# A change to a kernel

A Trainium2 kernel in Tile for eight cores. Each change is traced through the code before it is run; then its result is given, and at the end why.

## The inputs

From the reference program:

~~~python
kernel_name = 'mk_adaln_d2_jaxref_r4_4881b5'
~~~

The reference program's inputs, by name, type and shape, before any split over the cores:

~~~text
L0_attn_query: bfloat16 [4, 1024, 256]
L0_attn_Wq: bfloat16 [256, 256]
L0_attn_bq: bfloat16 [256]
L0_attn_Wk: bfloat16 [256, 256]
L0_attn_bk: bfloat16 [256]
L0_attn_Wv: bfloat16 [256, 256]
L0_attn_bv: bfloat16 [256]
L0_attn_Wo: bfloat16 [256, 256]
L0_attn_bo: bfloat16 [256]
L0_attn_conv_w: bfloat16 [16, 16, 3]
L0_attn_conv_b: bfloat16 [16]
L0_ffn_W_fc: bfloat16 [1024, 256]
L0_ffn_W_proj: bfloat16 [256, 1024]
L0_c: bfloat16 [4, 256]
L0_wmod: bfloat16 [256, 1536]
L1_attn_Wq: bfloat16 [256, 256]
L1_attn_bq: bfloat16 [256]
L1_attn_Wk: bfloat16 [256, 256]
L1_attn_bk: bfloat16 [256]
L1_attn_Wv: bfloat16 [256, 256]
L1_attn_bv: bfloat16 [256]
L1_attn_Wu: bfloat16 [256, 256]
L1_attn_bu: bfloat16 [256]
L1_attn_Wo: bfloat16 [256, 256]
L1_attn_bo: bfloat16 [256]
L1_attn_scale: bfloat16 [256]
L1_ffn_Wg: bfloat16 [256, 8]
L1_ffn_W1: bfloat16 [8, 256, 512]
L1_ffn_W2: bfloat16 [8, 256, 512]
L1_ffn_W3: bfloat16 [8, 512, 256]
L1_c: bfloat16 [4, 256]
L1_wmod: bfloat16 [256, 1536]
~~~

## The kernel

This version passes the check below. Parts that the changes do not touch are left out, as marked.

~~~python
import numpy as np
from concourse import mybir
import concourse.bass as bass
from concourse.masks import make_identity
F32 = mybir.dt.float32
F16 = mybir.dt.float16
BF = mybir.dt.bfloat16
FR = mybir.dt.float32r
A = mybir.ActivationFunctionType
O = mybir.AluOpType
AX = mybir.AxisListType.X
THETA = None
def _spike_count(y):
    mem, s = 0.0, 0
    for _ in range(5):
        r = 1.0 if mem > 1.0 else 0.0
        mem = 0.9 * mem + y - r
        s += mem > 1.0
    return s
def _thresholds():
    th = []
    for j in range(1, 6):
        lo, hi = 0.0, 4.0
        for _ in range(80):
            mid = 0.5 * (lo + hi)
            if _spike_count(mid) >= j:
                hi = mid
            else:
                lo = mid
        th.append(lo)
    return th
def input_shard_spec():
    b = ("core_a", "core_b")
    return {
        "L0_attn_query": (b, None, None),
        "L0_c": (b, None),
        "L1_c": (b, None),
        "L0_attn_conv_w": ("hbm", None, None),
    }
def kernel(tc, ins, outs):
    nc = tc.nc
    out = outs[0]
    pe, act, dve, pool, sp = nc.tensor, nc.scalar, nc.vector, nc.gpsimd, nc.sync
    pid = nc.partition_id()
    hf = pid % 2
# ... lines 46 to 49 left out
    with (
        tc.sbuf_pool(name="const", bufs=1) as cp,
        tc.sbuf_pool(name="main", bufs=1) as mp,
        tc.sbuf_pool(name="work", bufs=2) as wp,
    ):
        _body(tc, nc, ins, outs[0], pid, hf, flag_dram, cp, mp, wp)
def _body(tc, nc, ins, out, pid, hf, flag_dram, cp, mp, wp):
    pe, act, dve, pool, sp = nc.tensor, nc.scalar, nc.vector, nc.gpsimd, nc.sync
    x_in = ins["L0_attn_query"]
    orecv = cp.tile([128, 8, 512], BF, name="orecv")
    srecv = cp.tile([128, 8, 256], BF, name="srecv")
    yrecv = [cp.tile([128, 8, 512], BF, name="yrecv%d" % i) for i in range(2)]
    kcm = tc.sbuf_pool(name="attk", bufs=1)
    kp = kcm.__enter__()
    scm = tc.sbuf_pool(name="stage0", bufs=1)
    s0 = scm.__enter__()
    xt = mp.tile([128, 8, 256], BF, name="xt")
    sp.dma_start(out=xt[:, 0:4, :], in_=x_in[0, bass.ds(hf * 512, 512), :].rearrange("(j p) e -> p j e", p=128))
    sp.dma_start(out=xt[:, 4:8, :], in_=x_in[0, bass.ds(512 - hf * 512, 512), :].rearrange("(j p) e -> p j e", p=128))
    def load(name, shape, src, eng=sp, dtype=BF, pool_=cp):
        t = pool_.tile(shape, dtype, name=name)
        eng.dma_start(out=t[:], in_=src)
        return t
    def stash(dst, src, eng=sp):
        eng.dma_start(out=dst, in_=src)
        return dst
    def part(t, lo_, a):
        return lambda f: t[:].rearrange("p r f -> p (r f)")[:, lo_ : lo_ + a * f].rearrange("p (a f) -> p a f", a=a)
    c0 = load("c0", [128, 2], ins["L0_c"][0].rearrange("(a p) -> p a", p=128), act)
    wm0a = stash(part(orecv, 0, 2)(512), ins["L0_wmod"][:, 0:512].rearrange("(a p) f -> p a f", p=128), act)
    wk = load("wk", [128, 2, 256], ins["L0_attn_Wk"][:, :].rearrange("(a p) f -> p a f", p=128), act, pool_=s0)
    wq = load("wq", [128, 2, 256], ins["L0_attn_Wq"][:, :].rearrange("(a p) f -> p a f", p=128), act, pool_=s0)
    cw = load("cw", [16, 8, 3], ins["L0_attn_conv_w"][:, :, :].rearrange("o h t -> h o t"))
    flg = cp.tile([128, 4], F32, name="flg")
    sp.dma_start(out=flg[:], in_=flag_dram[bass.ds(pid, 1), :].broadcast_to([128, 4]))
    bk0 = load("bk0", [128, 2], ins["L0_attn_bk"][:].rearrange("(a p) -> p a", p=128))
    bq0 = load("bq0", [128, 2], ins["L0_attn_bq"][:].rearrange("(a p) -> p a", p=128))
    wv = s0.tile([128, 2, 256], BF, name="wv")
    bv0 = cp.tile([128, 2], BF, name="bv0")
    for i in range(2):
        rows = bass.ds(hf * 128 if i == 0 else 128 - hf * 128, 128)
        sp.dma_start(out=wv[:, i, :], in_=ins["L0_attn_Wv"][rows, :])
        sp.dma_start(out=bv0[:, i : i + 1], in_=ins["L0_attn_bv"][rows].rearrange("(p a) -> p a", a=1))
    wm0b = stash(part(orecv, 1024, 2)(1024), ins["L0_wmod"][:, 512:1536].rearrange("(a p) f -> p a f", p=128))
    bo0 = load("bo0", [1, 256], ins["L0_attn_bo"][:].rearrange("(a p) -> a p", a=1))
    wo = cp.tile([128, 2, 256], BF, name="wo")
    wo_src = ins["L0_attn_Wo"]
    sp.dma_start(out=wo[:, :, 0:128], in_=wo_src[:, bass.ds(hf * 128, 128)].rearrange("(a p) f -> p a f", p=128))
    sp.dma_start(out=wo[:, :, 128:256], in_=wo_src[:, bass.ds(128 - hf * 128, 128)].rearrange("(a p) f -> p a f", p=128))
    wfc = stash(part(yrecv[0], 0, 8)(256), ins["L0_ffn_W_fc"][:, :].rearrange("(a p) f -> p a f", p=128))
    wpj = stash(part(yrecv[0], 2048, 2)(1024), ins["L0_ffn_W_proj"][:, :].rearrange("(a p) f -> p a f", p=128))
    c1 = load("c1", [128, 2], ins["L1_c"][0].rearrange("(a p) -> p a", p=128))
    bq1 = load("bq1", [128, 2], ins["L1_attn_bq"][:].rearrange("(a p) -> p a", p=128))
    bk1 = load("bk1", [128, 2], ins["L1_attn_bk"][:].rearrange("(a p) -> p a", p=128))
    sc1 = load("sc1", [128, 2], ins["L1_attn_scale"][:].rearrange("(a p) -> p a", p=128))
    bvu1 = cp.tile([1, 512], BF, name="bvu1")
    sp.dma_start(out=bvu1[:, 0:256], in_=ins["L1_attn_bv"][:].rearrange("(a p) -> a p", a=1))
    sp.dma_start(out=bvu1[:, 256:512], in_=ins["L1_attn_bu"][:].rearrange("(a p) -> a p", a=1))
    bo1 = load("bo1", [1, 256], ins["L1_attn_bo"][:].rearrange("(a p) -> a p", a=1))
    wg = load("wg", [128, 2, 8], ins["L1_ffn_Wg"][:, :].rearrange("(a p) f -> p a f", p=128))
    mw1 = cp.tile([128, 8, 2, 512], BF, name="mw1")
    mw2 = cp.tile([128, 8, 2, 512], BF, name="mw2")
    for h in range(2):
        e = slice(4 * h, 4 * h + 4)
        sp.dma_start(out=mw1[:, e], in_=ins["L1_ffn_W1"][e].rearrange("x (a p) f -> p x a f", p=128))
        sp.dma_start(out=mw2[:, e], in_=ins["L1_ffn_W2"][e].rearrange("x (a p) f -> p x a f", p=128))
    QT = kp.tile([128, 2, 1024], FR, name="QT")
    Kp = kp.tile([128, 2, 2, 514], F32, name="Kp")
    V = kp.tile([128, 8, 8, 17], F16, name="V")
    xT = s0.tile([128, 2, 1024], BF, name="xT")
    rbc = s0.tile([128, 1024], F32, name="rbc")
    wt = cp.tile([128, 2, 24], F32, name="wt")
    wfcT = cp.tile([128, 2, 1024], BF, name="wfcT")
    wpjT = cp.tile([128, 8, 256], BF, name="wpjT")
    woTg = cp.tile([128, 2, 256], F16, name="woTg")
    l1T = {n: cp.tile([128, 2, 256], BF, name="l1T" + n) for n in ("Wq", "Wk")}
    l1vuT = cp.tile([128, 2, 512], BF, name="l1vuT")
    l1oT = cp.tile([128, 2, 256], F16, name="l1oT")
    sched = tc.manual_schedule()
    sched.__enter__()
    id32 = cp.tile([128, 128], F32, name="id32")
    id16 = cp.tile([128, 128], F16, name="id16")
    idb = cp.tile([128, 128], BF, name="idb")
    make_identity(nc, id32[:])
    dve.tensor_copy(idb[:], id32[:])
    dve.tensor_copy(id16[:], id32[:])
    phalf = cp.tile([128, 8], F32, name="phalf")
    pool.memset(phalf[:], -0.5)
    sel = cp.tile([16, 256], BF, name="sel")
    pool.memset(sel[:], 1.0)
    pool.affine_select(out=sel[:], in_=sel[:], pattern=[[1, 256]], compare_op=O.is_ge, fill=0.0, base=0, channel_multiplier=-16)
    pool.affine_select(out=sel[:], in_=sel[:], pattern=[[-1, 256]], compare_op=O.is_ge, fill=0.0, base=15, channel_multiplier=16)
    ones_row = cp.tile([1, 128], F16, name="ones_row")
    pool.memset(ones_row[:], 1.0)
    pool.memset(V[:], 1.0)
    cmask = cp.tile([128, 128], F32, name="cmask")
    pool.memset(cmask[:], 1.0)
    pool.affine_select(out=cmask[:], in_=cmask[:], pattern=[[1, 128]], compare_op=O.is_ge, fill=0.0, base=0, channel_multiplier=-1)
    bmask = cp.tile([128, 4, 32], F32, name="bmask")
    pool.memset(bmask[:], 1.0)
    pool.affine_select(out=bmask[:], in_=bmask[:], pattern=[[-32, 4], [0, 32]], compare_op=O.is_ge, fill=0.0, base=0, channel_multiplier=1)
    pool.affine_select(out=bmask[:], in_=bmask[:], pattern=[[32, 4], [0, 32]], compare_op=O.is_ge, fill=0.0, base=31, channel_multiplier=-1)
    def rstd_of(var_ap, n, tag):
        v = wp.tile([128, 8], F32, name="rv_" + tag, tag="rv")
        r = wp.tile([128, 8], F32, name="rr_" + tag, tag="rr", bufs=4)
        pool.tensor_scalar(v[:, :n], var_ap, 1e-5, 1.0, op0=O.add, op1=O.mult)
        pool.tensor_tensor(r[:, :n], v[:, :n], phalf[:, :n], op=O.pow)
        return r
    def stats(src, mv):
        st = wp.tile([128, 6], F32, name="bst", tag="bst", bufs=4)
        dve.bn_stats(st[:], src)
        dve.bn_aggr(mv, st[:])
    def vcopy(d, s):
        dve.tensor_copy(d, s)
    def acopy(d, s):
        act.activation(d, s, A.Copy)
    def silu_col(c, tag):
        t = cp.tile([128, 2], F32, name="sct" + tag)
        cf = cp.tile([128, 2], F32, name="scf" + tag)
        s = cp.tile([128, 2], F32, name="scs" + tag)
        s2 = cp.tile([128, 2, 2], F16, name="scp" + tag)
        act.activation(t[:], c[:], A.Tanh, scale=0.5)
        dve.tensor_scalar(cf[:], c[:], 0.5, None, op0=O.mult)
        dve.scalar_tensor_tensor(s[:], t[:], 1.0, cf[:], op0=O.add, op1=O.mult)
        dve.tensor_copy(s2[:, 0, :], s[:])
        dve.tensor_tensor(s2[:, 1, :], s[:], s2[:, 0, :], op=O.subtract)
        return s2
    def columns(ps, s2, wsl, vs, tag):
        n = 2 * len(vs)
        for i, v in enumerate(vs):
            for hh in range(2):
                for k in range(2):
                    pe.matmul(ps[:, 2 * i + hh : 2 * i + hh + 1], lhsT=wsl(v)[:, k, hh * 128 : hh * 128 + 128],
                              rhs=s2[:, 0, k : k + 1], start=k == 0, stop=k == 1)
        cols = cp.tile([128, n], F32, name="cols" + tag)
        dve.tensor_copy(cols[:], ps[:, 0:n])
        for i in range(1, len(vs), 2):
            dve.tensor_scalar(cols[:, 2 * i : 2 * i + 2], ps[:, 2 * i : 2 * i + 2], 1.0, None, op0=O.add)
        return cols
    def gates(ps, s2, wsl, tag, scratch):
        for g_, v in enumerate((2, 5)):
# ... lines 191 to 195 left out
        g = cp.tile([128, 512], F32, name="gate" + tag)
        ab = scratch.tile([128, 512], F32, name="gab" + tag, tag="gab", bufs=1)
        act.activation(ab[:], ps[:], A.Abs, scale=2.0)
        dve.tensor_scalar(g[:], ps[:], 0.0, 0.5, op0=O.is_ge, op1=O.subtract)
        dve.scalar_tensor_tensor(g[:], ab[:], 0.5, g[:], op0=O.max, op1=O.mult)
        return g
    pcm = tc.psum_pool(name="ps0", bufs=2)
    pp = pcm.__enter__()
    def transpose_x(n):
        ps = pp.tile([128, 2, 4, 128], BF, name="trx", tag="trw")
        for k in range(2):
            for jj in range(4):
                pe.transpose(ps[:, k, jj, :], xt[:, 4 * n + jj, k * 128 : k * 128 + 128], idb[:])
        acopy(xT[:, :, n * 512 : n * 512 + 512], ps[:].rearrange("p k j f -> p k (j f)"))
    mv = cp.tile([128, 8, 2], F32, name="mv0")
    r = cp.tile([128, 8], F32, name="r0")
    r2 = cp.tile([128, 2, 8], F16, name="r2")
    def x_stats(n):
        js = slice(4 * n, 4 * n + 4)
        for j in range(4 * n, 4 * n + 4):
            stats(xt[:, j, :], mv[:, j, :])
        pool.tensor_scalar(r[:, js], mv[:, js, 1], 1e-5, 1.0, op0=O.add, op1=O.mult)
        pool.tensor_tensor(r[:, js], r[:, js], phalf[:, js], op=O.pow)
    def r_split(n):
        js = slice(4 * n, 4 * n + 4)
        dve.tensor_copy(r2[:, 0, js], r[:, js])
        dve.tensor_tensor(r2[:, 1, js], r[:, js], r2[:, 0, js], op=O.subtract)
    def r_row(n):
        pr = pp.tile([128, 512], F32, name="pr", tag="prj")
        for j in range(4):
            for z_ in range(2):
                jj = 4 * n + j
                pe.matmul(pr[:, j * 128 : j * 128 + 128], lhsT=r2[:, z_, jj : jj + 1].to_broadcast([128, 128]), rhs=id16[:], start=z_ == 0, stop=z_ == 1)
        acopy(rbc[:, n * 512 : n * 512 + 512], pr[:])
    rs = cp.tile([128, 2, 3, 2], F32, name="rs")
    nmean = cp.tile([128, 3, 2], F32, name="nmean")
    prow = pp.tile([128, 512], F32, name="prow", tag="prow", bufs=1)
    def shift(i, w, a):
        junk = s0.tile([128, 256], BF, name="wjunk", tag="wjunk", bufs=2)
        dve.scalar_tensor_tensor(junk[:], prow[:, 0:256], 1.0, w[:, a, :], op0=O.mult, op1=O.mult, accum_out=rs[:, 1, i, a : a + 1])
    def scaled(i, w, a):
        wf = s0.tile([128, 256], F32, name="wf", tag="wf", bufs=4)
        dve.scalar_tensor_tensor(wf[:], prow[:, 256:512], 1.0, w[:, a, :], op0=O.add, op1=O.mult, accum_out=rs[:, 0, i, a : a + 1])
        dve.tensor_scalar(nmean[:, i, a : a + 1], rs[:, 0, i, a : a + 1], -1.0 / 256.0, None, op0=O.mult)
        return wf
    def part_hi(i, a, wf):
        h = s0.tile([128, 256], F16, name="wh", tag="wh", bufs=4)
        act.activation(h[:], wf[:], A.Identity, bias=nmean[:, i, a : a + 1])
        return h
    def part_lo(i, a, wf, h):
        l = s0.tile([128, 256], F16, name="wl", tag="wl", bufs=4)
        dve.scalar_tensor_tensor(l[:], wf[:], nmean[:, i, a : a + 1], h[:], op0=O.add, op1=O.subtract)
        return l
    def weight_parts(i, w):
        wf = [scaled(i, w, a) for a in range(2)]
        h = [part_hi(i, a, wf[a]) for a in range(2)]
        l = [part_lo(i, a, wf[a], h[a]) for a in range(2)]
        return h, l
    def weight_T(i, parts):
        ts = []
        for z_ in range(2):
            t = s0.tile([128, 2, 256], F16, name="wT%d%d" % (i, z_))
            ps = pp.tile([128, 2, 2, 128], F16, name="trq", tag="trw")
            for a in range(2):
                for k in range(2):
                    pe.transpose(ps[:, k, a, :], parts[z_][a][:, k * 128 : k * 128 + 128], id16[:])
            (vcopy if z_ else acopy)(t[:].rearrange("p k (a f) -> p (k a) f", a=2), ps[:].rearrange("p k a f -> p (k a) f"))
            ts.append(t)
        return ts
    def project(w, m, n):
        ps = pp.tile([128, 512], F32, name="prj", tag="prj")
        i = 0
        for z_ in range(2):
            for k in range(2):
                pe.matmul(ps[:], lhsT=w[z_][:, k, m * 128 : m * 128 + 128], rhs=xT[:, k, n * 512 : n * 512 + 512], start=i == 0, stop=i == 3)
                i += 1
        return ps
    def k_out(m, n):
        ps = project(wkT, m, n)
        dve.tensor_tensor(Kp[:, m, n, 1:513], ps[:], rbc[:, n * 512 : n * 512 + 512], op=O.mult)
    def k_pads(m):
        for n, col, src, f, c in ((0, 0, (1, 512), 0, 0), (1, 513, (0, 1), 0, 0), (0, 513, (1, 1), 1, 1), (1, 0, (0, 512), 1, 1)):
            act.activation(Kp[:, m, n, col : col + 1], Kp[:, m, src[0], src[1] : src[1] + 1], A.Identity, scale=flg[:, f : f + 1], bias=padc[:, c, m : m + 1])
    def q_scale(m, n):
        ps = project(wqT, m, n)
        qf = s0.tile([128, 512], F32, name="qf", tag="qf", bufs=2)
        dve.tensor_tensor(qf[:], ps[:], rbc[:, n * 512 : n * 512 + 512], op=O.mult)
        act.activation(QT[:, m, n * 512 : n * 512 + 512], qf[:], A.Identity, scale=0.25, bias=bq[:, m : m + 1])
    Kc = {}
    def conv_steps(o, m, eng):
        if m == 0:
            Kc[o] = kp.tile([128, 2, 1024], FR, name="kc", tag="kc", bufs=4)
        taps = [Kp[:, m, :, t : t + 512] for t in range(3)]
        w = [wt[:, m, 3 * o + t : 3 * o + t + 1] for t in range(3)]
        dst = Kc[o][:, m, :].rearrange("p (s f) -> p s f", s=2)
        if eng is dve:
            a = kp.tile([128, 2, 512], F32, name="cva", tag="cva", bufs=2)
            first = (lambda: act.activation(a[:], taps[1], A.Copy, scale=w[1])) if o == 0 else (lambda: dve.tensor_scalar(a[:], taps[1], w[1], None, op0=O.mult))
            return [
                first,
                lambda: dve.scalar_tensor_tensor(a[:], taps[0], w[0], a[:], op0=O.mult, op1=O.add),
                lambda: dve.scalar_tensor_tensor(dst, taps[2], w[2], a[:], op0=O.mult, op1=O.add),
            ]
        a = kp.tile([128, 2, 512], F32, name="cpa", tag="cpa", bufs=1)
        b = kp.tile([128, 2, 512], F32, name="cpb", tag="cpb", bufs=1)
        return [
            lambda: pool.tensor_scalar(a[:], taps[0], w[0], 0.0, op0=O.mult, op1=O.add),
            lambda: pool.tensor_scalar(b[:], taps[1], w[1], 0.0, op0=O.mult, op1=O.add),
            lambda: pool.tensor_tensor(a[:], a[:], b[:], op=O.add),
            lambda: pool.tensor_scalar(b[:], taps[2], w[2], 0.0, op0=O.mult, op1=O.add),
            lambda: pool.tensor_tensor(dst, a[:], b[:], op=O.add),
        ]
    def conv(o, m, eng):
        for f in conv_steps(o, m, eng):
            f()
    s_0 = silu_col(c0, "0")
    x_stats(0)
    transpose_x(0)
    for k in range(2):
        pe.matmul(prow[:], lhsT=s_0[:, 0, k : k + 1].to_broadcast([128, 128]), rhs=wm0a[:, k, :], start=k == 0, stop=k == 1)
    transpose_x(1)
    kparts = weight_parts(1, wk)
    x_stats(1)
    wkT = weight_T(1, kparts)
    for a in range(2):
        shift(1, wk, a)
    bk = cp.tile([128, 2], F32, name="bk")
    dve.tensor_tensor(bk[:], rs[:, 1, 1, :], bk0[:], op=O.add)
    padc = cp.tile([128, 2, 2], F32, name="padc")
    dve.tensor_scalar(padc[:, 0, :], bk[:], flg[:, 2:3], None, op0=O.mult)
    dve.tensor_scalar(padc[:, 1, :], bk[:], flg[:, 0:1], -1.0, op0=O.mult, op1=O.mult)
    pw = pp.tile([128, 2, 24], F32, name="pw", tag="small", bufs=1)
    for m in range(2):
        pe.matmul(pw[:, m, :], lhsT=sel[:, m * 128 : m * 128 + 128], rhs=cw[:].rearrange("h o t -> h (o t)"), start=True, stop=True)
    r_split(0)
    r_row(0)
    r_split(1)
    r_row(1)
    dve.tensor_copy(wt[:], pw[:])
    k_out(0, 0)
    k_out(0, 1)
    k_pads(0)
    qparts = weight_parts(0, wq)
    c00 = conv_steps(0, 0, dve)
    c01 = conv_steps(0, 1, dve)
    c00[0]()
    k_out(1, 0)
    k_out(1, 1)
    k_pads(1)
    c00[1]()
    c01[0]()
    c00[2]()
    wqT = weight_T(0, qparts)
    for a in range(2):
        shift(0, wq, a)
    bq = cp.tile([128, 2], F32, name="bq")
    dve.tensor_tensor(bq[:], rs[:, 1, 0, :], bq0[:], op=O.add)
    dve.tensor_scalar(bq[:], bq[:], 0.25, None, op0=O.mult)
    q_scale(0, 1)
    q_scale(1, 1)
    c01[1]()
    c01[2]()
    wvT = s0.tile([128, 2, 128], F16, name="wvT")
    wf = scaled(2, wv, 0)
    vh = part_hi(2, 0, wf)
    psv = pp.tile([128, 2, 128], F16, name="trv", tag="trw")
    for k in range(2):
        pe.transpose(psv[:, k, :], vh[:, k * 128 : k * 128 + 128], id16[:])
    acopy(wvT[:], psv[:])
    for j2 in range(4):
        ps = pp.tile([128, 2, 128], F32, name="prv", tag="prj")
        for jj in range(2):
            j = 2 * j2 + jj
            for k in range(2):
                pe.matmul(ps[:, jj, :], lhsT=xT[:, k, j * 128 : j * 128 + 128], rhs=wvT[:, k, :], start=k == 0, stop=k == 1)
            act.activation(V[:, j, :, 0:16], ps[:, jj, :].rearrange("p (o d) -> p o d", o=8), A.Copy, scale=r[:, j : j + 1])
    q_scale(0, 0)
    q_scale(1, 0)
    for a in range(2):
        shift(2, wv, a)
    cv = cp.tile([128, 2], F32, name="cv")
    dve.tensor_tensor(cv[:], rs[:, 1, 2, :], bv0[:], op=O.add)
    pcm.__exit__(None, None, None)
    scm.__exit__(None, None, None)
    Oo = mp.tile([128, 4, 8, 16], F16, name="Oo")
    Own = mp.tile([128, 4, 8, 16], F16, name="Own")
    ORDER = [4, 5, 6, 7, 0, 1, 2, 3]
    units = [(o, q) for o in range(8) for q in ORDER]
    w0 = lambda v: wm0b[:, :, v * 256 - 512 : v * 256 - 256]
    late = {}
    with (
        tc.psum_pool(name="psS", bufs=3, reuse_waits="tile") as pS,
        tc.psum_pool(name="psT", bufs=1, reuse_waits="tile") as pT,
        tc.psum_pool(name="psO", bufs=1, reuse_waits="tile") as pO,
        tc.sbuf_pool(name="att", bufs=3, reuse_waits="tile") as ap,
    ):
        P, PT, OP = {}, {}, {}
        Obank = pO.tile([128, 2, 8, 17], F32, name="Obank")
        def scores(i):
            o, q = units[i]
            S = pS.tile([128, 1024], F32, name="S", tag="S")
            for m in range(2):
                for n in range(2):
                    pe.matmul(S[:, n * 512 : n * 512 + 512], lhsT=QT[:, m, q * 128 : q * 128 + 128], rhs=Kc[o][:, m, n * 512 : n * 512 + 512], start=m == 0, stop=m == 1)
            nm = ap.tile([128, 1], F32, name="nm", tag="nm", bufs=4)
            dve.tensor_reduce(nm[:], S[:], axis=AX, op=O.max, negate=True)
            return S, nm
        def expo(i, S, nm):
            P[i] = ap.tile([128, 1024], F16, name="P", tag="P", bufs=4)
            act.activation(P[i][:], S[:], A.Exp, bias=nm[:])
        def transp(i):
            ps = pT.tile([128, 1024], F16, name="pt", tag="pt")
            for kb in range(8):
                pe.transpose(ps[:, kb * 128 : kb * 128 + 128], P[i][:, kb * 128 : kb * 128 + 128], id16[:])
            PT[i] = ap.tile([128, 1024], F16, name="PT", tag="PT")
            if i % 2:
                dve.tensor_copy(PT[i][:], ps[:])
            else:
                act.activation(PT[i][:], ps[:], A.Copy)
            del P[i]
        def av(i):
            o, q = units[i]
            for kb in range(8):
                pe.matmul(Obank[:, o % 2, q, :], lhsT=PT[i][:, kb * 128 : kb * 128 + 128], rhs=V[:, kb, o, :], start=kb == 0, stop=kb == 7)
            del PT[i]
        def norm_o(i):
            o, q = units[i]
            if q in (7, 3):
                g = 4 if q == 7 else 0
                rc = ap.tile([128, 4], F32, name="rc", tag="rc")
                dve.reciprocal(rc[:], Obank[:, o % 2, g : g + 4, 16])
                dst = Oo if q == 7 else Own
                dve.tensor_tensor(dst[:, :, o, :], Obank[:, o % 2, g : g + 4, 0:16], rc[:].unsqueeze(2).to_broadcast([128, 4, 16]), op=O.mult)
        def side_w(dsts, blocks, copy):
            ps = pT.tile([128, 8, 128], BF, name="ptw", tag="pt")
            for i, b in enumerate(blocks):
                pe.transpose(ps[:, i, :], b, idb[:])
            copy(dsts, ps)
        def side_gate():
            late["gate0"] = gates(pT.tile([128, 512], F32, name="ptg", tag="pt"), s_0, w0, "0", ap)
        def side_cols():
            late["cols0"] = columns(pT.tile([128, 8], F32, name="ptc", tag="pt"), s_0, w0, (3, 4), "0")
        def side_wo():
            def out_(d, ps):
                for k in range(2):
                    dve.tensor_tensor(woTg[:, k, :], ps[:, 2 * k : 2 * k + 2, :].rearrange("p a f -> p (a f)"), late["gate0"][:, 0:256], op=O.mult)
            side_w(None, [wo[:, a, k * 128 : k * 128 + 128] for k in range(2) for a in range(2)], out_)
            late["gbo"] = cp.tile([1, 256], F16, name="gbo")
            dve.tensor_tensor(late["gbo"][:], bo0[:], late["gate0"][0:1, 0:256], op=O.mult)
        def side_fc(k, copy):
            side_w(wfcT[:, k, :].rearrange("p (a f) -> p a f", a=8), [wfc[:, a, k * 128 : k * 128 + 128] for a in range(8)], lambda d, ps: copy(d, ps[:]))
        def side_pj(a, copy):
            side_w(wpjT[:, :, a * 128 : a * 128 + 128], [wpj[:, a, f * 128 : f * 128 + 128] for f in range(8)], lambda d, ps: copy(d, ps[:]))
        side = {6: side_gate, 9: side_cols, 12: side_wo, 15: lambda: side_fc(0, acopy), 18: lambda: side_fc(1, vcopy), 21: lambda: side_pj(0, acopy), 24: lambda: side_pj(1, vcopy)}
        for o in (1, 2, 3):
            for m in range(2):
                conv(o, m, pool)
        n = len(units)
        for i in range(n + 3):
# ... lines 455 to 458 left out
            if i in (13, 20, 28):
                for m in range(2):
                    conv({13: 5, 20: 6, 28: 7}[i], m, pool)
            if i == 34:
                cc_cm = tc.collective(replica_groups=[list(range(8))], shared_outs=[orecv[:], srecv[:], yrecv[0][:], yrecv[1][:]], sems=4)
                cc = cc_cm.__enter__()
            sc = scores(i) if i < n else None
            if 0 <= i - 3 < n:
                av(i - 3)
                norm_o(i - 3)
            if 0 <= i - 2 < n:
                transp(i - 2)
            if sc:
                expo(i, *sc)
            if i in side:
                side[i]()
            if i - 3 == n - 5:
                cc.remote_dma_broadcast_einops(orecv[:], Oo[:].rearrange("p j o d -> p (j o d)").bitcast(BF), remote_sem=cc.sems[0], repeat="R p f -> S p R f")
                cc.wait_inc(cc.sems[0], 16, acquire=[orecv[:]])
    sched.__exit__(None, None, None)
    cols0, gate0, gbo = late["cols0"], late["gate0"], late["gbo"]
    kcm.__exit__(None, None, None)
    lcm = tc.sbuf_pool(name="late", bufs=1, reuse_waits="tile")
    mp = lcm.__enter__()
    l1w = {n: mp.tile([128, 2, 256], BF, name="l1" + n) for n in ("Wk", "Wq", "Wv", "Wu", "Wo")}
    wm1 = mp.tile([128, 2, 1536], BF, name="wm1")
    sp.dma_start(out=wm1[:], in_=ins["L1_wmod"][:, :].rearrange("(a p) f -> p a f", p=128))
    for n, t in l1w.items():
        sp.dma_start(out=t[:], in_=ins["L1_attn_" + n][:, :].rearrange("(a p) f -> p a f", p=128))
    mw3 = mp.tile([128, 8, 4, 256], BF, name="mw3")
    for h in range(2):
        e = slice(4 * h, 4 * h + 4)
        sp.dma_start(out=mw3[:, e], in_=ins["L1_ffn_W3"][e].rearrange("x (a p) f -> p x a f", p=128))
    fcm = tc.sbuf_pool(name="ffn", bufs=2, reuse_waits="tile")
    wp = fcm.__enter__()
    x1 = mp.tile([128, 4, 256], F32, name="x1")
    x2 = mp.tile([128, 4, 256], F32, name="x2")
    x3 = mp.tile([128, 4, 256], F32, name="x3")
    theta = _thresholds()
    def norm_T(pp, x, cols, ci, dst, tag):
        for j in range(4):
            m_ = wp.tile([128, 2], F32, name="mv" + tag, tag="mvn", bufs=4)
            stats(x[:, j, :], m_[:])
            r = rstd_of(m_[:, 1:2], 1, tag + str(j))
            xn_ = wp.tile([128, 256], F16, name="xn" + tag, tag="xnn", bufs=4)
            dve.tensor_scalar(xn_[:], x[:, j, :], m_[:, 0:1], r[:, 0:1], op0=O.subtract, op1=O.mult)
            pt = pp.tile([128, 2, 128], F16, name="ptn" + tag, tag="ptn")
            for k in range(2):
                pe.transpose(pt[:, k, :], xn_[:, k * 128 : k * 128 + 128], id16[:])
            for k in range(2):
                act.activation(dst[:, k, j * 128 : j * 128 + 128], pt[:, k, :], A.Identity, scale=cols[:, ci + 2 + k : ci + 3 + k], bias=cols[:, ci + k : ci + k + 1])
    with tc.psum_pool(name="ps2", bufs=2) as pp:
        orot = mp.tile([128, 512], F16, name="orot")
        peer = orecv[:].rearrange("p (b h) f -> p b h f", h=2)
        dve.tensor_copy(orot[:].bitcast(BF), peer[:, bass.ds(pid // 2, 1), bass.ds(1 - hf, 1), :].rearrange("p a b f -> p (a b f)"))
        OT = mp.tile([128, 2, 512], F16, name="OT")
        for j in range(4):
            pt = pp.tile([128, 2, 128], F16, name="pto", tag="ptn")
            pe.transpose(pt[:, 0, :], Own[:, j].rearrange("p o d -> p (o d)"), id16[:])
            pe.transpose(pt[:, 1, :], orot[:, j * 128 : j * 128 + 128], id16[:])
            for k in range(2):
                act.activation(OT[:, k, j * 128 : j * 128 + 128], pt[:, k, :], A.Identity, bias=cv[:, k : k + 1])
            px = pp.tile([128, 256], F32, name="px", tag="px")
            for k in range(2):
                pe.matmul(px[:], lhsT=OT[:, k, j * 128 : j * 128 + 128], rhs=woTg[:, k, :], start=k == 0, stop=False)
            pe.matmul(px[:], lhsT=ones_row[:], rhs=gbo[:], start=False, stop=True)
            dve.tensor_tensor(x1[:, j, :], px[:], xt[:, j, :], op=O.add)
        h2 = mp.tile([128, 2, 512], F16, name="h2")
        norm_T(pp, x1, cols0, 0, h2, "a")
        hid = wp.tile([128, 8, 512], BF, name="hid", bufs=1)
        for f in range(8):
            ph = pp.tile([128, 512], F32, name="ph", tag="ph")
            for k in range(2):
                pe.matmul(ph[:], lhsT=wfcT[:, k, f * 128 : f * 128 + 128], rhs=h2[:, k, :], start=k == 0, stop=k == 1)
            rl = wp.tile([128, 512], F16, name="rl", tag="rl", bufs=3)
            act.activation(rl[:], ph[:], A.Relu)
            dve.tensor_tensor(hid[:, f, :], rl[:], rl[:], op=O.mult)
        gb5 = cp.tile([128, 256], F32, name="gb5")
        dve.tensor_scalar(gb5[:], gate0[:, 256:512], 0.2, None, op0=O.mult)
        for j in range(4):
            py = pp.tile([128, 256], F32, name="py", tag="px")
            for f in range(8):
                pe.matmul(py[:], lhsT=hid[:, f, j * 128 : j * 128 + 128], rhs=wpjT[:, f, :], start=f == 0, stop=f == 7)
            cnt = wp.tile([128, 256], BF, name="cnt", tag="cnt")
            dve.tensor_scalar(cnt[:], py[:], theta[0], None, op0=O.is_gt)
            for t in theta[1:]:
                dve.scalar_tensor_tensor(cnt[:], py[:], t, cnt[:], op0=O.is_gt, op1=O.add)
            sg = wp.tile([128, 256], F32, name="sg", tag="sg")
            dve.tensor_tensor(sg[:], cnt[:], gb5[:], op=O.mult)
            dve.tensor_tensor(x2[:, j, :], sg[:], x1[:, j, :], op=O.add)
        def transw(dst, blocks, copy):
            ps = pp.tile([128, 8, 128], BF, name="trw", tag="ptn")
            for i, b in enumerate(blocks):
                pe.transpose(ps[:, i, :], b, idb[:])
            if copy:
                copy(dst, ps[:, 0 : len(blocks), :])
            return ps
# ... lines 556 to 561 left out
        cols1 = columns(pp.tile([128, 8], F32, name="pc1", tag="px"), s_1, w1, (0, 1, 3, 4), "1")
        gate1 = gates(pp.tile([128, 512], F32, name="pg1", tag="ph"), s_1, w1, "1", wp)
        pso = transw(None, [l1w["Wo"][:, a, k * 128 : k * 128 + 128] for k in range(2) for a in range(2)], None)
        sc1f = cp.tile([128, 2], F32, name="sc1f")
# ... lines 566 to 568 left out
        gbo1 = cp.tile([1, 256], F16, name="gbo1")
        dve.tensor_tensor(gbo1[:], bo1[:], gate1[0:1, 0:256], op=O.mult)
        bqf = cp.tile([128, 4], F32, name="bqf")
        bqm = cp.tile([128, 4], F32, name="bqm")
# ... lines 573 to 575 left out
        h3 = mp.tile([128, 2, 512], F16, name="h3")
# ... lines 577 to 580 left out
    q1 = wp.tile([128, 2, 512], F16, name="q1", bufs=1)
    k1 = wp.tile([128, 2, 512], F16, name="k1", bufs=1)
    kn = wp.tile([128, 4, 256], F16, name="kn", bufs=1)
    vu = wp.tile([128, 4, 512], F16, name="vu", bufs=1)
    St = wp.tile([128, 4, 2, 128], BF, name="St", bufs=1)
# ... lines 586 to 589 left out
    ):
        for i, (w, dst) in enumerate(((l1T["Wk"], k1), (l1T["Wq"], q1))):
            bi = 2 if i == 0 else 0
            for m in range(2):
                ps = pp.tile([128, 512], F32, name="pqk", tag="b")
                for k in range(2):
                    pe.matmul(ps[:], lhsT=w[:, k, m * 128 : m * 128 + 128], rhs=h3[:, k, :], start=k == 0, stop=k == 1)
                e = wp.tile([128, 512], F32, name="eluE", tag="eluE")
                a = wp.tile([128, 512], F32, name="eluA", tag="eluA")
# ... lines 599 to 601 left out
        for j in range(4):
            ps = pp.tile([128, 512], F32, name="pvu", tag="b")
# ... lines 604 to 607 left out
        for j in range(4):
            pt = pp.tile([128, 2, 128], F16, name="ptk", tag="b")
# ... lines 610 to 612 left out
        Sps = [pS.tile([128, 128], F32, name="S%d" % m) for m in range(2)]
# ... lines 614 to 620 left out
        Rm = wp.tile([128, 2, 128], BF, name="Rm", bufs=1)
        first = srecv[:].rearrange("p (b h) f -> p b h f", h=2)[:, :, 0, :]
        dve.tensor_scalar(Rm[:].rearrange("p m f -> p (m f)"), first[:, bass.ds(pid // 2, 1), :].rearrange("p a f -> p (a f)"), flg[:, 0:1], None, op0=O.mult)
        z = wp.tile([128, 4, 256], F16, name="z", bufs=1)
        ET = {}
        for cpair in range(2):
            eps = [pE.tile([128, 4, 128], F32, name="e%d" % hl, tag="e%d" % hl) for hl in range(4)]
# ... lines 628 to 633 left out
            for hl in range(4):
                t = wp.tile([128, 4, 128], BF, name="et", tag="et", bufs=8)
                dve.tensor_tensor(t[:], eps[hl][:], cmask[:].unsqueeze(1).to_broadcast([128, 4, 128]), op=O.mult)
                ET[cpair, hl] = t
        for j in range(4):
            po = pp.tile([128, 256], F32, name="po", tag="b")
# ... lines 640 to 651 left out
            sq = wp.tile([128, 256], BF, name="sq", tag="sq")
            ss = wp.tile([128, 2], F32, name="ss", tag="ss", bufs=4)
            act.activation(sq[:], po[:], A.Square, accum_out=ss[:, 0:1])
            rm = wp.tile([128, 2], F32, name="rm", tag="rm", bufs=4)
            pool.tensor_scalar(ss[:, 1:2], ss[:, 0:1], 1.0 / 256.0, 0.0, op0=O.mult, op1=O.add)
            half = wp.tile([128, 1], F32, name="half", tag="half", bufs=4)
# ... lines 658 to 662 left out
        zT = wp.tile([128, 2, 512], F16, name="zT", bufs=1)
        for j in range(4):
            pt = pp.tile([128, 2, 128], F16, name="ptz", tag="b")
# ... lines 666 to 668 left out
            px = pp.tile([128, 256], F32, name="px3", tag="b")
# ... lines 670 to 676 left out
    h4 = mp.tile([128, 2, 512], F16, name="h4")
    acc = mp.tile([128, 4, 256], F32, name="acc")
# ... lines 679 to 682 left out
    ):
        norm_T(pG, x3, cols1, 4, h4, "c")
        comb = mp.tile([128, 4, 8], F32, name="comb")
        pl = pG.tile([128, 4, 8], F32, name="pl", tag="ptn")
# ... lines 687 to 689 left out
        lg = mp.tile([128, 4, 8], F32, name="lg")
        dve.tensor_copy(lg[:], pl[:])
        top = mp.tile([128, 4, 8], F32, name="top")
        for j in range(4):
            dve.max(top[:, j, :], lg[:, j, :])
        wd = mp.tile([128, 4, 2], F32, name="wd")
# ... lines 696 to 699 left out
        cm = mp.tile([128, 2, 4, 8], F32, name="cm")
# ... lines 701 to 704 left out
        for e in range(8):
            g = wp.tile([128, 4, 512], F16, name="moeg", tag="moeg")
            for f in range(4):
                pa = pH.tile([128, 512], F32, name="pa", tag="pa")
                pb = pH.tile([128, 512], F32, name="pbm", tag="pb")
# ... lines 710 to 713 left out
                s = wp.tile([128, 512], F16, name="sil", tag="sil", bufs=3)
                act.activation(s[:], pa[:], A.Silu)
                dve.tensor_tensor(g[:, f, :], pb[:], s[:], op=O.mult)
            for j in range(4):
                py = pY.tile([128, 256], F32, name="pym", tag="py")
# ... lines 719 to 724 left out
        ys = mp.tile([128, 4, 256], BF, name="ys")
        for g2 in range(2):
            for j in (2 * g2, 2 * g2 + 1):
                t = wp.tile([128, 256], F32, name="fin", tag="fin")
# ... lines 729 to 741 left out
~~~

## The check

Each version is built for the chip and then run in the instruction-level simulator with its race detector on. The run must end, and the outputs must be finite and agree with the reference within bounds. A version can fail by a data race, a semaphore race, a deadlock, NaN or inf, wrong values, a read of memory that it has not written, or a refusal by the build. The simulator fills memory that was never written with NaN and refuses most reads of bytes that still belong to an earlier tile. Tile gives a tile its slot at its first write; tiles of one tag take their slots in the order in which the code first writes them, while other ready work may be reordered; a deadlock over slots is found when the kernel is built. The race detector takes semaphore waits and drains, with what follows from them, as order. Queue order serves between TensorE's matmuls and transposes, except in the row-tile case below; on another engine it does not order a compute instruction's write after an earlier compute instruction's read, whatever the distance. It also counts as data races, when nothing orders them, two engines on one PSUM bank and 32-partition quadrant, reads included; two matmuls from different row tiles of one tiling mode into one bank and quadrant; and two Pool instructions in which different Q7 cores both read or both write the same 16 partitions, the cores being counted from each operand's start partition. A wait on an engine's compute instruction covers its earlier compute instructions. Most reads of SBUF or PSUM bytes last written under another tensor's name are refused, padding included.

## Change 1, to the kernel above

~~~diff
--- before.py
+++ after.py
@@ -78,7 +78,7 @@
     c0 = load("c0", [128, 2], ins["L0_c"][0].rearrange("(a p) -> p a", p=128), act)
     wm0a = stash(part(orecv, 0, 2)(512), ins["L0_wmod"][:, 0:512].rearrange("(a p) f -> p a f", p=128), act)
     wk = load("wk", [128, 2, 256], ins["L0_attn_Wk"][:, :].rearrange("(a p) f -> p a f", p=128), act, pool_=s0)
-    wq = load("wq", [128, 2, 256], ins["L0_attn_Wq"][:, :].rearrange("(a p) f -> p a f", p=128), act, pool_=s0)
+    wq = load("wq", [128, 2, 256], ins["L0_attn_Wq"][:, :].rearrange("(a p) f -> p a f", p=128), sp, pool_=s0)
     cw = load("cw", [16, 8, 3], ins["L0_attn_conv_w"][:, :, :].rearrange("o h t -> h o t"))
     flg = cp.tile([128, 4], F32, name="flg")
     sp.dma_start(out=flg[:], in_=flag_dram[bass.ds(pid, 1), :].broadcast_to([128, 4]))
@@ -98,10 +98,6 @@
     sp.dma_start(out=wo[:, :, 128:256], in_=wo_src[:, bass.ds(128 - hf * 128, 128)].rearrange("(a p) f -> p a f", p=128))
     wfc = stash(part(yrecv[0], 0, 8)(256), ins["L0_ffn_W_fc"][:, :].rearrange("(a p) f -> p a f", p=128))
     wpj = stash(part(yrecv[0], 2048, 2)(1024), ins["L0_ffn_W_proj"][:, :].rearrange("(a p) f -> p a f", p=128))
-    c1 = load("c1", [128, 2], ins["L1_c"][0].rearrange("(a p) -> p a", p=128))
-    bq1 = load("bq1", [128, 2], ins["L1_attn_bq"][:].rearrange("(a p) -> p a", p=128))
-    bk1 = load("bk1", [128, 2], ins["L1_attn_bk"][:].rearrange("(a p) -> p a", p=128))
-    sc1 = load("sc1", [128, 2], ins["L1_attn_scale"][:].rearrange("(a p) -> p a", p=128))
     bvu1 = cp.tile([1, 512], BF, name="bvu1")
     sp.dma_start(out=bvu1[:, 0:256], in_=ins["L1_attn_bv"][:].rearrange("(a p) -> a p", a=1))
     sp.dma_start(out=bvu1[:, 256:512], in_=ins["L1_attn_bu"][:].rearrange("(a p) -> a p", a=1))
@@ -210,10 +206,12 @@
     mv = cp.tile([128, 8, 2], F32, name="mv0")
     r = cp.tile([128, 8], F32, name="r0")
     r2 = cp.tile([128, 2, 8], F16, name="r2")
-    def x_stats(n):
+    def x_stats(n, js_of):
         js = slice(4 * n, 4 * n + 4)
-        for j in range(4 * n, 4 * n + 4):
+        for j in js_of:
             stats(xt[:, j, :], mv[:, j, :])
+        if js_of[-1] % 4 != 3:
+            return
         pool.tensor_scalar(r[:, js], mv[:, js, 1], 1e-5, 1.0, op0=O.add, op1=O.mult)
         pool.tensor_tensor(r[:, js], r[:, js], phalf[:, js], op=O.pow)
     def r_split(n):
@@ -246,11 +244,6 @@
         l = s0.tile([128, 256], F16, name="wl", tag="wl", bufs=4)
         dve.scalar_tensor_tensor(l[:], wf[:], nmean[:, i, a : a + 1], h[:], op0=O.add, op1=O.subtract)
         return l
-    def weight_parts(i, w):
-        wf = [scaled(i, w, a) for a in range(2)]
-        h = [part_hi(i, a, wf[a]) for a in range(2)]
-        l = [part_lo(i, a, wf[a], h[a]) for a in range(2)]
-        return h, l
     def weight_T(i, parts):
         ts = []
         for z_ in range(2):
@@ -262,8 +255,8 @@
             (vcopy if z_ else acopy)(t[:].rearrange("p k (a f) -> p (k a) f", a=2), ps[:].rearrange("p k a f -> p (k a) f"))
             ts.append(t)
         return ts
-    def project(w, m, n):
-        ps = pp.tile([128, 512], F32, name="prj", tag="prj")
+    def project(w, m, n, ps=None):
+        ps = pp.tile([128, 512], F32, name="prj", tag="prj") if ps is None else ps
         i = 0
         for z_ in range(2):
             for k in range(2):
@@ -275,9 +268,9 @@
         dve.tensor_tensor(Kp[:, m, n, 1:513], ps[:], rbc[:, n * 512 : n * 512 + 512], op=O.mult)
     def k_pads(m):
         for n, col, src, f, c in ((0, 0, (1, 512), 0, 0), (1, 513, (0, 1), 0, 0), (0, 513, (1, 1), 1, 1), (1, 0, (0, 512), 1, 1)):
-            act.activation(Kp[:, m, n, col : col + 1], Kp[:, m, src[0], src[1] : src[1] + 1], A.Identity, scale=flg[:, f : f + 1], bias=padc[:, c, m : m + 1])
-    def q_scale(m, n):
-        ps = project(wqT, m, n)
+            pool.tensor_scalar(Kp[:, m, n, col : col + 1], Kp[:, m, src[0], src[1] : src[1] + 1], flg[:, f : f + 1], padc[:, c, m : m + 1], op0=O.mult, op1=O.add)
+    def q_scale(m, n, ps=None):
+        ps = project(wqT, m, n, ps)
         qf = s0.tile([128, 512], F32, name="qf", tag="qf", bufs=2)
         dve.tensor_tensor(qf[:], ps[:], rbc[:, n * 512 : n * 512 + 512], op=O.mult)
         act.activation(QT[:, m, n * 512 : n * 512 + 512], qf[:], A.Identity, scale=0.25, bias=bq[:, m : m + 1])
@@ -309,14 +302,27 @@
         for f in conv_steps(o, m, eng):
             f()
     s_0 = silu_col(c0, "0")
-    x_stats(0)
-    transpose_x(0)
     for k in range(2):
         pe.matmul(prow[:], lhsT=s_0[:, 0, k : k + 1].to_broadcast([128, 128]), rhs=wm0a[:, k, :], start=k == 0, stop=k == 1)
+    x_stats(0, range(4))
+    transpose_x(0)
+    wfk = [scaled(1, wk, a) for a in range(2)]
     transpose_x(1)
-    kparts = weight_parts(1, wk)
-    x_stats(1)
-    wkT = weight_T(1, kparts)
+    x_stats(1, range(4, 6))
+    khi = [part_hi(1, a, wfk[a]) for a in range(2)]
+    klo = [part_lo(1, a, wfk[a], khi[a]) for a in range(2)]
+    x_stats(1, range(6, 8))
+    wkT = weight_T(1, (khi, klo))
+    r_split(0)
+    r_row(0)
+    pw = pp.tile([128, 2, 24], F32, name="pw", tag="small", bufs=1)
+    for m in range(2):
+        pe.matmul(pw[:, m, :], lhsT=sel[:, m * 128 : m * 128 + 128], rhs=cw[:].rearrange("h o t -> h (o t)"), start=True, stop=True)
+    dve.tensor_copy(wt[:], pw[:])
+    r_split(1)
+    wfq = [scaled(0, wq, a) for a in range(2)]
+    k_out(0, 0)
+    r_row(1)
     for a in range(2):
         shift(1, wk, a)
     bk = cp.tile([128, 2], F32, name="bk")
@@ -324,59 +330,49 @@
     padc = cp.tile([128, 2, 2], F32, name="padc")
     dve.tensor_scalar(padc[:, 0, :], bk[:], flg[:, 2:3], None, op0=O.mult)
     dve.tensor_scalar(padc[:, 1, :], bk[:], flg[:, 0:1], -1.0, op0=O.mult, op1=O.mult)
-    pw = pp.tile([128, 2, 24], F32, name="pw", tag="small", bufs=1)
-    for m in range(2):
-        pe.matmul(pw[:, m, :], lhsT=sel[:, m * 128 : m * 128 + 128], rhs=cw[:].rearrange("h o t -> h (o t)"), start=True, stop=True)
-    r_split(0)
-    r_row(0)
-    r_split(1)
-    r_row(1)
-    dve.tensor_copy(wt[:], pw[:])
-    k_out(0, 0)
     k_out(0, 1)
+    qhi = [part_hi(0, a, wfq[a]) for a in range(2)]
     k_pads(0)
-    qparts = weight_parts(0, wq)
+    qlo = [part_lo(0, a, wfq[a], qhi[a]) for a in range(2)]
     c00 = conv_steps(0, 0, dve)
     c01 = conv_steps(0, 1, dve)
     c00[0]()
     k_out(1, 0)
+    c00[1]()
     k_out(1, 1)
     k_pads(1)
-    c00[1]()
+    wqT = weight_T(0, (qhi, qlo))
+    c00[2]()
     c01[0]()
-    c00[2]()
-    wqT = weight_T(0, qparts)
     for a in range(2):
         shift(0, wq, a)
     bq = cp.tile([128, 2], F32, name="bq")
     dve.tensor_tensor(bq[:], rs[:, 1, 0, :], bq0[:], op=O.add)
     dve.tensor_scalar(bq[:], bq[:], 0.25, None, op0=O.mult)
     q_scale(0, 1)
+    c01[1]()
     q_scale(1, 1)
-    c01[1]()
     c01[2]()
+    pcm.__exit__(None, None, None)
     wvT = s0.tile([128, 2, 128], F16, name="wvT")
-    wf = scaled(2, wv, 0)
-    vh = part_hi(2, 0, wf)
-    psv = pp.tile([128, 2, 128], F16, name="trv", tag="trw")
-    for k in range(2):
-        pe.transpose(psv[:, k, :], vh[:, k * 128 : k * 128 + 128], id16[:])
-    acopy(wvT[:], psv[:])
-    for j2 in range(4):
-        ps = pp.tile([128, 2, 128], F32, name="prv", tag="prj")
-        for jj in range(2):
-            j = 2 * j2 + jj
+    cv = cp.tile([128, 2], F32, name="cv")
+    def v_weights(ps):
+        vh = part_hi(2, 0, scaled(2, wv, 0))
+        for k in range(2):
+            pe.transpose(ps[:, k, :], vh[:, k * 128 : k * 128 + 128], id16[:])
+        acopy(wvT[:], ps[:])
+    def v_shift():
+        for a in range(2):
+            shift(2, wv, a)
+        dve.tensor_tensor(cv[:], rs[:, 1, 2, :], bv0[:], op=O.add)
+    def v_out(n, ps):
+        for jj in range(4):
+            j = 4 * n + jj
             for k in range(2):
                 pe.matmul(ps[:, jj, :], lhsT=xT[:, k, j * 128 : j * 128 + 128], rhs=wvT[:, k, :], start=k == 0, stop=k == 1)
+        for jj in range(4):
+            j = 4 * n + jj
             act.activation(V[:, j, :, 0:16], ps[:, jj, :].rearrange("p (o d) -> p o d", o=8), A.Copy, scale=r[:, j : j + 1])
-    q_scale(0, 0)
-    q_scale(1, 0)
-    for a in range(2):
-        shift(2, wv, a)
-    cv = cp.tile([128, 2], F32, name="cv")
-    dve.tensor_tensor(cv[:], rs[:, 1, 2, :], bv0[:], op=O.add)
-    pcm.__exit__(None, None, None)
-    scm.__exit__(None, None, None)
     Oo = mp.tile([128, 4, 8, 16], F16, name="Oo")
     Own = mp.tile([128, 4, 8, 16], F16, name="Own")
     ORDER = [4, 5, 6, 7, 0, 1, 2, 3]
@@ -446,7 +442,15 @@
             side_w(wfcT[:, k, :].rearrange("p (a f) -> p a f", a=8), [wfc[:, a, k * 128 : k * 128 + 128] for a in range(8)], lambda d, ps: copy(d, ps[:]))
         def side_pj(a, copy):
             side_w(wpjT[:, :, a * 128 : a * 128 + 128], [wpj[:, a, f * 128 : f * 128 + 128] for f in range(8)], lambda d, ps: copy(d, ps[:]))
-        side = {6: side_gate, 9: side_cols, 12: side_wo, 15: lambda: side_fc(0, acopy), 18: lambda: side_fc(1, vcopy), 21: lambda: side_pj(0, acopy), 24: lambda: side_pj(1, vcopy)}
+        def psum_t(shape, dt=F32):
+            return pT.tile(shape, dt, name="pts", tag="pt")
+        before = {
+            1: lambda: v_out(0, psum_t([128, 4, 128])),
+            2: lambda: v_out(1, psum_t([128, 4, 128])),
+            3: lambda: (q_scale(0, 0, psum_t([128, 512])), q_scale(1, 0, psum_t([128, 512]))),
+        }
+        v_weights(psum_t([128, 2, 128], F16))
+        side = {5: v_shift, 6: side_gate, 9: side_cols, 12: side_wo, 15: lambda: side_fc(0, acopy), 18: lambda: side_fc(1, vcopy), 21: lambda: side_pj(0, acopy), 24: lambda: side_pj(1, vcopy)}
         for o in (1, 2, 3):
             for m in range(2):
                 conv(o, m, pool)
@@ -462,6 +466,8 @@
             if i == 34:
                 cc_cm = tc.collective(replica_groups=[list(range(8))], shared_outs=[orecv[:], srecv[:], yrecv[0][:], yrecv[1][:]], sems=4)
                 cc = cc_cm.__enter__()
+            if i in before:
+                before[i]()
             sc = scores(i) if i < n else None
             if 0 <= i - 3 < n:
                 av(i - 3)
@@ -477,10 +483,15 @@
                 cc.wait_inc(cc.sems[0], 16, acquire=[orecv[:]])
     sched.__exit__(None, None, None)
     cols0, gate0, gbo = late["cols0"], late["gate0"], late["gbo"]
+    scm.__exit__(None, None, None)
     kcm.__exit__(None, None, None)
     lcm = tc.sbuf_pool(name="late", bufs=1, reuse_waits="tile")
     mp = lcm.__enter__()
     l1w = {n: mp.tile([128, 2, 256], BF, name="l1" + n) for n in ("Wk", "Wq", "Wv", "Wu", "Wo")}
+    c1 = load("c1", [128, 2], ins["L1_c"][0].rearrange("(a p) -> p a", p=128), pool_=mp)
+    bq1 = load("bq1", [128, 2], ins["L1_attn_bq"][:].rearrange("(a p) -> p a", p=128), pool_=mp)
+    bk1 = load("bk1", [128, 2], ins["L1_attn_bk"][:].rearrange("(a p) -> p a", p=128), pool_=mp)
+    sc1 = load("sc1", [128, 2], ins["L1_attn_scale"][:].rearrange("(a p) -> p a", p=128), pool_=mp)
     wm1 = mp.tile([128, 2, 1536], BF, name="wm1")
     sp.dma_start(out=wm1[:], in_=ins["L1_wmod"][:, :].rearrange("(a p) f -> p a f", p=128))
     for n, t in l1w.items():
~~~

### Trace

1. Hunks in order.
 - `wq` load moves from the ACT to the SP queue.
 - `c1`, `bq1`, `bk1`, `sc1` leave `cp` and are loaded later into the pool `late`.
 - `x_stats` takes a list of j and returns early before the `r` update if the list does not end a group of four.
 - `weight_parts` is removed and its parts are inlined.
 - `project` and `q_scale` take an optional PSUM tile.
 - `k_pads` moves from ACT to Pool.
 - The K/Q prologue is reordered.
 - `pcm.__exit__` (pool `ps0`) now precedes the V work, which becomes `v_weights`, `v_shift` and `v_out`.
 - `scm.__exit__` moves behind the schedule.
 - `psum_t` draws from `pT` tag `pt`; `before` and `side[5]` run the deferred work.

2. `wq` on SP. The tile is written whole by one DMA before `scaled(0, wq, a)` reads it. Only the issuing queue differs, and the reader waits on the DMA's completion. Closed by the dependency that Tile tracks on the tile.

3. `x_stats`. The calls are `range(4)`, `range(4, 6)` and `range(6, 8)`. Last elements mod 4: 3, 1, 3. So `r[:, 0:4]` is formed after j=3, nothing is formed after j=5, and `r[:, 4:8]` after j=7, when all of `mv[:, 4:8]` is written. `r_split(0)` and `r_split(1)` follow their groups. Closed.

4. `k_pads` on Pool. Operands: `Kp` in SBUF F32; `flg[:, f : f + 1]` and `padc[:, c, m : m + 1]` are both F32 in SBUF. The Trainium skill (VectorE) asks two [P,1] scalars to share a dtype, and these do. Pool touches no PSUM here. The arithmetic is src*flg + padc, the same as Identity(scale*in + bias). `padc` is written before `k_out(0, 1)`, and `k_pads(0)` follows both `k_out(0, n)`. All 128 partitions are used in place, so each Q7 core stays on its own 16. Closed.

5. Prologue slots. Tag `trw` (2 buffers): trx0, trx1, trq z0, trq z1, then two for `wqT`; each is copied out before the slot's third user. Tag `prj` (2 buffers): `pr`(0), `k_out(0,0)`, `pr`(1), `k_out(0,1)` and so on, each read by `acopy` or a DVE multiply. Tag `wf` (4): two for k, two for q, then one for v, whose slot held `wfk[0]`, last read by `klo[0]`. Tag `wh` (4): `khi` twice, `qhi` twice, then `vh` on `khi[0]`'s slot, last read in `weight_T(1, ...)`. All earlier in code order. Closed.

6. Does `k_out` come before its row? `k_out(0, 0)` needs `rbc[:, 0:512]` from `r_row(0)`; `k_out(0, 1)` needs `r_row(1)`, issued before it. Closed. `bq` is formed before `q_scale(0, 1)`, and for the deferred `q_scale(0, 0)` too.

7. SBUF, since `stage0` now stays alive beside `att`. In bytes per partition, printed tiles only, padded to 32: `cp` about 89056; `main` 4096+1024+1024 = 6144; outer `work` 128; `attk` 8192+8224+2176+32768+8192+4096+4096 = 67744; `stage0` 11264 + 17920 = 29184; `att` 128+8192+6144+96+2048 = 16608. The sum is 208864 against about 208 KiB, so about 4,000 bytes remain. Tiles on left-out lines of `gates` and of the 556-561 range could take some of it; the printed lines fit.

8. PSUM around `pcm.__exit__`. `ps0` holds `trw` 2 banks, `prj` 2, `prow` 1 and `small` 1: 6 banks. After it, `psS` has 3 buffers of 4096 bytes = 6 banks, `psT` one 2048-byte bank, and `psO` 2*8*17*4 = 1088 bytes, one bank. These total 8, the whole PSUM, so every bank of `ps0` is handed on, `prow`'s included.

9. Who still uses a `ps0` tile after the exit? `v_out` and the late `q_scale` use `psum_t`. `v_weights` calls `scaled(2, wv, 0)`, which reads `prow[:, 256:512]`. `v_shift` calls `shift(2, wv, a)`, which reads `prow[:, 0:256]`. `prow = pp.tile([128, 512], F32, name="prow", ...)` is from `ps0`, and no line copies it to SBUF. Before the change both reads stood in front of `pcm.__exit__`. So two kinds of reads now come after the pool is closed.

10. Run by hand. `v_weights` runs before the loop: its DVE read of `prow` precedes any S write, though `pts` in `psT` may itself lie on `prow`'s bank; the transposes into it follow `vh`, which follows that read. Then i=0: `scores(0)` writes S slot 0. i=1: `v_out(0)` writes `pt`, then `scores(1)` writes S slot 1. i=2: `scores(2)` writes S slot 2. i=3: `av(0)` writes `Obank`. By i=3 all eight banks have a new owner. `side[5]` runs `v_shift` at the end of trip 5.

11. What orders the new owner of `prow`'s bank against `v_shift`? A tile's release depends on all its accessors, and `v_shift` is one. So the first write of the new tile waits for a DVE instruction of trip 5. If the new tile is an S slot: its matmul waits for `v_shift`; on DVE the `tensor_reduce` of that S stands before `v_shift` in the manual schedule's order and waits for the matmul. That closes a cycle. If it is the `pt` bank: the transposes of `v_weights` wait for `v_shift`, while trip 1 and later AV work, whose DVE instructions stand ahead of it, wait on `wvT` and V. If it is `Obank`: `av(0)` at i=3 waits, `transp` and `norm_o` follow, PE stalls at `av(0)` before `scores(4)`, and the reduce of `scores(4)` precedes `v_shift` on DVE. Every placement gives a cycle.

12. Could the release be fixed at pool exit instead, blind to later accessors? Then S overwrites `prow` and `v_shift` reads bytes last written under another tensor's name, which the simulator refuses. Or the builder rejects a tile of a closed pool. No placement leaves `prow` intact, so the version cannot produce the reference.

13. Remaining places. `c1` and its companions have their first printed writer in `late`, ahead of the layer-1 block; their readers are partly on left-out lines after it. `kcm` exits after `scm`, in stack order. `v_out(1)` runs at i=2 and the first `av` at i=3, so V is full. ORDER starts with q=4..7, from `q_scale(m, 1)`; q=0 is first needed at i=4 and `q_scale(m, 0)` runs at i=3. Closed.

14. Weighing. The one fault is `prow` read after its pool is given away; it holds on every schedule. With releases that wait for all accessors it should appear as a cycle of waits found at build; a refused read of another tile's bytes is the second likeliest form, a builder's refusal the third. The forecast is a deadlock.

Verdict before the run: it deadlocks (chance of passing: 4 in 100).

### Result

The version deadlocked.

~~~text
concourse.bass_interp.DeadlockException: Deadlock detected!
Core 0, ins I-430, BassTilePoolBoundary (release boundary of pool ps0) from kernel.py::356 deadlocked waiting for instruction I-671, InstTensorScalarPtr from kernel.py::233 to complete in instruction I-430
Core 0, ins I-430, BassTilePoolBoundary (release boundary of pool ps0) from kernel.py::356 deadlocked waiting for instruction I-673, InstTensorScalarPtr from kernel.py::233 to complete in instruction I-430
Core 0, ins I-430, BassTilePoolBoundary (release boundary of pool ps0) from kernel.py::356 deadlocked waiting for instruction I-3914, BassTileRelease from test.py::544 to start in instruction I-430
Core 0, ins I-435, BassTilePoolBoundary (alloc boundary of pool psS) from kernel.py::383 deadlocked waiting for instruction I-430, BassTilePoolBoundary (release boundary of pool ps0) from kernel.py::356 to start in instruction I-435
Core 0, ins I-503, InstMatmult from kernel.py::395 deadlocked waiting for instruction I-435, BassTilePoolBoundary (alloc boundary of pool psS) from kernel.py::383 to complete in instruction I-503
Core 0, ins I-504, InstMatmult from kernel.py::395 deadlocked waiting for instruction I-435, BassTilePoolBoundary (alloc boundary of pool psS) from kernel.py::383 to complete in instruction I-504
Core 0, ins I-504, InstMatmult from kernel.py::395 deadlocked waiting for instruction I-503, InstMatmult from kernel.py::395 to start in instruction I-504
Core 0, ins I-505, InstMatmult from kernel.py::395 deadlo
~~~

## Trying a fix

Steps 9 and 11 found it. Line 356 is `pcm.__exit__`; I-671 and I-673, line 233, are `shift(2, wv, a)` in `v_shift`; I-503 is the first `scores` matmul, behind `psS`'s boundary I-435. I-3914 is likely `prow`'s release. The message is cut.

~~~diff
--- before.py
+++ after.py
@@ -354,15 +354,16 @@
     q_scale(1, 1)
     c01[2]()
+    wfv = scaled(2, wv, 0)
+    for a in range(2):
+        shift(2, wv, a)
     pcm.__exit__(None, None, None)
     wvT = s0.tile([128, 2, 128], F16, name="wvT")
     cv = cp.tile([128, 2], F32, name="cv")
     def v_weights(ps):
-        vh = part_hi(2, 0, scaled(2, wv, 0))
+        vh = part_hi(2, 0, wfv)
         for k in range(2):
             pe.transpose(ps[:, k, :], vh[:, k * 128 : k * 128 + 128], id16[:])
         acopy(wvT[:], ps[:])
     def v_shift():
-        for a in range(2):
-            shift(2, wv, a)
         dve.tensor_tensor(cv[:], rs[:, 1, 2, :], bv0[:], op=O.add)
     def v_out(n, ps):
~~~

All three V reads of `prow` now precede the release of `ps0`, so its boundary waits only for earlier work. V transposes, projections and the late `q_scale` calls stay deferred. No tile is added: `wfv` takes the `wf` slot last read by `klo[0]`, and the roughly 4,000 bytes left in step 7 are unchanged. The remaining risk is a second fault in the `pt` rotation or the late loads, neither yet exercised past the deadlock. Chance of passing: 80 in 100.

The patched version passed the check.

The run confirms that the deadlock is gone and that no second fault in the `pt` rotation or the late loads stops the check; the patched version was not run on a chip. The patch cures the fault. It gives up the deferral of the two `shift(2, wv, a)` passes; `v_shift` keeps the `cv` add. No run tested the early `wfv` alone: in the failing version that read already stood before the loop. Another mend was not tried: copying `prow[:, 0:256]` to an SBUF tile before `pcm.__exit__` and letting `shift(2, wv, a)` read the copy would keep the two passes deferred. In F32 that takes 1024 bytes of the roughly 4,000 that step 7 counts as left.

## Why change 1 failed

The message shows the rule at work: a pool's release boundary waits for accessors of its tiles that come after it in the code too, and the alloc boundary of a pool that follows on its bytes, here `psS`, waits for that boundary. Inside `tc.manual_schedule()` the reduce of the first `S` stands ahead of `v_shift` on the vector queue, which closes the cycle; this last link is read from the code, since the message is cut before it. Before change 1 all three V reads of `prow` stood ahead of `pcm.__exit__`.

On a chip. The build stops while the instructions are being ordered, so no program exists and nothing reaches a chip.

The trace in hindsight. Steps 9 and 11 decided it. The `pt` case of step 11 gives a wrong reason: `av` has no DVE instruction, and `norm_o` first issues one at i=6, behind `v_shift`; in the printed lines of the loop, the DVE work ahead of `v_shift` is the reduces of `scores`, the odd copies of `transp` and, at i=3, the two `qf` multiplies of `q_scale`, which the stalled TensorE queue would hold. Step 11 argues per bank; the message shows a wait of the `psS` alloc boundary on the whole `ps0` release boundary, so which slot took the bank of `prow` did not matter, and the stall came already at `scores(0)`. The printed part shows no wait of `psT` or `psO`. Step 12's alternatives, a refused read or a builder's refusal, were guesses; the result rules them out. Recounts agree: `cp` 89056 with the layer-1 tiles, total 208864, leaving about 4,000, and PSUM 6 + 1 + 1 = 8 banks. Steps 7 and 13 rest in part on left-out lines; the patched version passed with both unchanged.

To carry over. When a pool's exit is moved earlier or work is deferred past it, list every later call that still reads or writes one of its tiles, including through helper closures. With a fixed order, check whether such an access stands behind an instruction that needs, directly or through another engine, a pool whose alloc boundary waits for that exit.
